# A change to a kernel

A Trainium2 kernel in Tile. Each change is traced through the code before it is run; then its result is given, and at the end why.

## The inputs

From the reference program:

~~~python
kernel_name = 'mk_decoder_preln_d2_seqx_r4_3b2358'
~~~

The reference program's inputs, by name, type and shape:

~~~text
x: float32 [16, 112, 512]
ctx_2048: float32 [16, 375, 512]
mask_BxSx4224_bf0: bool [16, 112, 1056]
L0_attn_weight_qkv: float32 [768, 512]
L0_attn_weight_proj: float32 [512, 512]
L0_xattn_ln_w: float32 [512]
L0_xattn_ln_b: float32 [512]
L0_xattn_wq: float32 [2048, 512]
L0_xattn_wq_scale: float32 []
L0_xattn_q_in_scale: float32 [512]
L0_xattn_wqx: float32 [2048, 512]
L0_xattn_wqx_scale: float32 []
L0_xattn_qx_in_scale: float32 [512]
L0_xattn_wk: float32 [1024, 512]
L0_xattn_wk_scale: float32 []
L0_xattn_k_in_scale: float32 [512]
L0_xattn_wv: float32 [1024, 512]
L0_xattn_wv_scale: float32 []
L0_xattn_v_in_scale: float32 [512]
L0_xattn_w_kv_x: float32 [2048, 512]
L0_xattn_qln_w: float32 [128]
L0_xattn_qln_b: float32 [128]
L0_xattn_kln_w: float32 [128]
L0_xattn_kln_b: float32 [128]
L0_xattn_qxln_w: float32 [128]
L0_xattn_qxln_b: float32 [128]
L0_xattn_kxln_w: float32 [128]
L0_xattn_kxln_b: float32 [128]
L0_xattn_wproj: float32 [512, 4096]
L0_xattn_proj_w_scale: float32 []
L0_xattn_proj_in_scale: float32 []
L0_xattn_proj_smooth: float32 [4096]
L0_ffn_gate_w: float32 [512, 8]
L0_ffn_w1: float32 [8, 512, 448]
L0_ffn_w2: float32 [8, 448, 512]
L0_ffn_w3: float32 [8, 512, 448]
L0_ffn_sw1: float32 [512, 448]
L0_ffn_sw2: float32 [448, 512]
L0_ffn_sw3: float32 [512, 448]
L0_ffn_expert_bias: float32 [8]
L1_attn_Wq: float32 [512, 512]
L1_attn_bq: float32 [512]
L1_attn_Wk: float32 [512, 512]
L1_attn_bk: float32 [512]
L1_attn_Wv: float32 [512, 512]
L1_attn_bv: float32 [512]
L1_attn_Wo: float32 [512, 512]
L1_attn_bo: float32 [512]
L1_xattn_wq: float32 [512, 512]
L1_xattn_wk: float32 [512, 512]
L1_xattn_wv: float32 [512, 512]
L1_xattn_wo: float32 [512, 512]
L1_ffn_W_up: float32 [2048, 512]
L1_ffn_W_gate: float32 [2048, 512]
L1_ffn_W_down: float32 [512, 2048]
~~~

## The kernel

This version passes the check below. Parts that the changes do not touch are left out, as marked.

~~~python
import math
from contextlib import ExitStack, contextmanager
import concourse.bass as bass
import concourse.tile as tile
from concourse import mybir
from concourse._compat import with_exitstack
from concourse.masks import make_identity
F32 = mybir.dt.float32
F32R = mybir.dt.float32r
BF16 = mybir.dt.bfloat16
U16 = mybir.dt.uint16
I32 = mybir.dt.int32
# ... lines 13 to 17 left out
P = 128
B, S, D = 16, 112, 512
SC = 375
CC = 125
NCH = 3
KC = D // P
# ... lines 24 to 26 left out
E, HID = 8, 448
HC = 112
MOE_WIDTHS = (KC * HID, KC * HID, 4 * D)
MT = (2 * B * S + E * (P - 1)) // P
# ... lines 31 to 33 left out
EPS = 1e-5
# ... lines 35 to 42 left out
class Ctx:
    @contextmanager
    def stage(self, name, **banks):
        pool = lambda n, **kw: self.tc.tile_pool(name=n, bufs=1, reuse_waits="tile", **kw)
        with pool(f"ps_{name}", space=PSUM) as self.psum, pool(name) as wk:
            self.banks = banks
            yield wk
def chunks(slot, at, c, n, rows=P):
    return slot[:rows, at : at + c * n].rearrange("p (c n) -> p c n", c=c)
def new_piece(k, what, dt=F32):
    return k.wpool.tile([P, PIECE], dt, tag="w", name=f"w_{what}", bufs=PIECES)
def load_piece(k, what, src):
    piece = new_piece(k, what)
    k.nc.sync.dma_start(out=piece[:, : src.shape[-1]], in_=src)
    return piece
def load_pieces(k, what, src, widths):
    pieces, at = [], 0
# ... lines 60 to 63 left out
def row_stats(k, rows, t):
    nc, n = k.nc, len(rows)
    st = k.small.tile([t, n, 6], F32, tag="bn_st", name="bn_st")
    mv = k.small.tile([t, n, 2], F32, tag="bn_mv", name="bn_mv")
    rs = k.small.tile([t, n], F32, tag="bn_rs", name="bn_rs")
# ... lines 69 to 73 left out
def normalize(k, dst, src, mv, rs, i):
    k.nc.vector.tensor_scalar(
        dst, src, mv[:, i, 0:1], rs[:, i : i + 1], ALU.subtract, ALU.mult
    )
def transposed(k, src, t):
    ps = k.psum.tile([P, KC, t], F32, tag="tr", name="ps_xt", bufs=k.banks["tr"])
    for c in range(KC):
        k.nc.tensor.transpose(ps[:, c, :], src[:, c * P : (c + 1) * P], k.ident[:t, :t])
    return ps
def block_xt(k, wk, rows, t):
    nc = k.nc
    xt = wk.tile([P, KC, len(rows) * t], F32, tag="xt", name="xt", bufs=1)
    mv, rs = row_stats(k, rows, t)
    for i, r in enumerate(rows):
        xn = wk.tile([t, D], F32, tag="xn", name="xn", bufs=2)
# ... lines 89 to 91 left out
class NarrowQuad:
    def __init__(self, k, wk, t, q, keys, v, dst, scale):
        self.k, self.wk, self.t, self.q, self.keys, self.v = k, wk, t, q, keys, v
        self.dst, self.scale = dst, scale
    def scores(self):
        k, nc, t, wk = self.k, self.k.nc, self.t, self.wk
        ps = k.psum.tile([t, 4, 512], F32, tag="quad", name="ps_s", bufs=1)
# ... lines 99 to 115 left out
        self.pr = []
        for r in range(4):
            sums = k.small.tile([t, 4], F32, tag="nq_s", name="nq_s")
            pr = wk.tile([t, 4, t], F32, tag="pr", name="pr", bufs=6)
            for j in range(4):
                nc.scalar.activation(
                    pr[:, j, :], ps[:, j, r * t : (r + 1) * t], AF.Exp, bias=mx[:, j, r : r + 1],
                    scale=self.scale, accum_out=sums[:, j : j + 1],
# ... lines 124 to 127 left out
    def transpose_probs(self, r):
        k, nc, t = self.k, self.k.nc, self.t
        ps = k.psum.tile([t, 4, t], F32, tag="tr", name="ps_pt", bufs=1)
        for j in range(4):
            nc.tensor.transpose(ps[:, j, :], self.pr[r][:, j, :], k.ident[:t, :t])
        self.pt = self.wk.tile([t, 4, t], F32, tag="ptt", name="ptt", bufs=2)
        nc.scalar.copy(self.pt, ps)
    def values(self, r):
        k, nc, t = self.k, self.k.nc, self.t
        if r == 0:
            self.av = k.psum.tile([P, 4, t], F32, tag="acc", name="ps_av", bufs=1)
        for j in range(4):
            nc.tensor.matmul(
                self.av[32 * j : 32 * j + 32, r, :], self.v(r, j), self.pt[:, j, :],
                start=True, stop=True,
            )
        if r == 3:
            nc.vector.tensor_copy(self.dst, self.av)
def narrow_attention(k, blocks):
    for step in blocks[0].before():
        step()
    todo, after = [], []
    for i, block in enumerate(blocks):
        todo += blocks[i + 1].before() if i + 1 < len(blocks) else []
        for group in range(block.groups):
            share = -(-len(todo) // (block.groups - group))
            quad = block.quad(group)
            quad.scores()
            for r in range(4):
                for _ in range(share // 4 + (r < share % 4)):
                    if todo:
                        todo.pop(0)()
                if r == 0 and after:
                    after.pop(0)()
                quad.transpose_probs(r)
                quad.values(r)
            after.append(lambda block=block, group=group: block.after(group))
    after.pop(0)()
# ... lines 166 to 176 left out
def out_rows(k, at, w, i, t, nk=KC):
    po = k.psum.tile([t, D], F32, tag="mm", name="ps_o", bufs=k.banks["mm"])
# ... lines 179 to 183 left out
class Attn0Block:
    def __init__(self, k, wk, first, groups):
        self.k, self.wk, self.first, self.groups = k, wk, first, groups
        self.rows = chunks(new_piece(k, "rows"), 0, GB, D)
        for i in range(groups):
            n = first + i
            k.nc.scalar.dma_start(
                out=self.rows[:, i, :], in_=k.a["x_sb"][n * P : (n + 1) * P, :]
            )
        self.rows = [self.rows[:, i, :] for i in range(groups)]
        self.at = {}
    def before(self):
        k, wk, nc, n = self.k, self.wk, self.k.nc, self.groups * P
        w0, w1, _ = k.weights["attn0"]
# ... lines 198 to 204 left out
        def wide(dst, w):
            ps = k.psum.tile([P, 512], F32, tag="mm", name="ps_q", bufs=2)
            for c in range(KC):
                nc.tensor.matmul(ps[:, :n], w[:, c], self.xt[:, c, :n], start=c == 0, stop=c == 3)
            nc.vector.tensor_copy(dst, ps[:, :n])
        def queries(g):
            wide(self.qt[:, g, :n], wq[:, :, g * P : (g + 1) * P])
        def values(i):
            pv = k.psum.tile([P, P], F32, tag="mm", name="ps_v", bufs=2)
            for c in range(KC):
                nc.tensor.matmul(
                    pv, self.xt[:, c, i * P : (i + 1) * P], wv[:, c, :], start=c == 0, stop=c == 3
                )
            nc.scalar.copy(self.vn[:, i, :], pv)
        return (
            [start, lambda: wide(self.kt[:, :n], wkk)]
            + [lambda g=g: queries(g) for g in range(4)]
            + [lambda i=i: values(i) for i in range(self.groups)]
            + ([lambda: first_weights(k, wk)] if self.first == GB else [])
        )
    def quad(self, i):
        self.at[i] = self.wk.tile([P, KC, P], F32, tag="at", name="at", bufs=2)
        tok = slice(i * P, (i + 1) * P)
# ... lines 228 to 231 left out
    def after(self, i):
        k, n = self.k, self.first + i
        po = out_rows(k, self.at[i], chunks(k.weights["attn0"][2], 0, KC, 512), 0, P)
        k.nc.vector.tensor_tensor(self.rows[i], self.rows[i], po, ALU.add)
        k.nc.sync.dma_start(out=k.x_dram[n * P : (n + 1) * P, :], in_=self.rows[i])
        last = n == B * S // P - 1
        for m in ([n - 1] if n else []) + ([n] if last else []):
            k.nc.sync.dma_start(
                out=k.x[m * P // B : (m + 1) * P // B],
# ... lines 241 to 247 stand in the diff
        mask = causal_mask(k, wk, P)
        m3 = mask.rearrange("p (a b) -> p a b", b=16)
        nc.gpsimd.affine_select(
            out=m3, in_=m3, pattern=[[16, 8], [0, 16]], compare_op=ALU.is_ge, fill=NEG,
            base=15, channel_multiplier=-1,
        )
        mask_to_bf(k, wk, mask)
        narrow_attention(
            k, [Attn0Block(k, wk, i, min(GB, total - i)) for i in range(0, total, GB)]
        )
def scaled_shift(k, dst, src, at):
    k.nc.scalar.activation(
        dst, src, AF.Identity, bias=k.vec[:, at + 1 : at + 2], scale=k.vec[:, at : at + 1]
    )
def rsqrt(k, dst, src, scale, bias):
    nc, n = k.nc, src.free_size()
    nc.gpsimd.tensor_scalar(dst, src, scale, bias, ALU.mult, ALU.add)
# ... lines 265 to 275 stand in the diff
    nc.vector.tensor_tensor(t, y, m, ALU.add)
    nc.gpsimd.tensor_tensor(dst, t, m, ALU.subtract)
class Weights:
    PARTS = {
        "self": (
            (0, 0, 512, 0, True), (1, 0, 256, 4, True), (1, 1024, 256, 8, False),
            (2, 0, 512, None, False),
        ),
        "cross": ((0, 0, 512, 12, True), (1, 0, 512, None, False)),
    }
# ... lines 286 to 302 stand in the diff
        n = heads.shape[1]
        mean = k.small.tile([P, 16], F32, tag="w_mean", name="w_mean")[:, :n]
# ... lines 305 to 327 stand in the diff
def two_parts(k, out, lhs, w, first=True, last=True):
    n = w[0].shape[1]
    for c in range(n):
        for i in range(2):
            k.nc.tensor.matmul(
# ... lines 333 to 377 stand in the diff
        for i in (1, 2):
            two_parts(k, pkv[:, 2 * i - 2 : 2 * i, :], lambda c: xq[:, i, c, :], self.w.get(i))
        self.v = wk.tile([S, 2, P], F32, tag="v", name="v", bufs=4)
        sq = wk.tile([S, 6, P], F32, tag="sq", name="sq", bufs=1)
        var = k.small.tile([S, 6], F32, tag="su_v", name="su_v")
        self.qk = wk.tile([S, 6, P], F32, tag="qk", name="qk", bufs=2)
        nc.scalar.activation(sq[:, :4], pq, AF.Square)
        nc.vector.tensor_reduce(var[:, :4], sq[:, :4], AX.X, ALU.add)
        nc.scalar.activation(sq[:, 4:], pkv[:, :2, :], AF.Square)
        nc.vector.tensor_reduce(var[:, 4:], sq[:, 4:], AX.X, ALU.add)
        rsqrt(k, var, var, 1.0 / P, EPS)
        for at, n, ps in ((0, 4, pq), (4, 2, pkv[:, :2, :])):
            nc.vector.tensor_tensor(
                self.qk[:, at : at + n], ps, bc(var[:, at : at + n].unsqueeze(2), [S, n, P]),
                ALU.mult,
            )
        nc.scalar.copy(self.v, pkv[:, 2:, :])
    def transpose(self):
        k, wk, nc = self.k, self.wk, self.k.nc
# ... lines 397 to 417 stand in the diff
            nc.scalar.activation(
                self.pr[:, h, :], ps[:, h, :], AF.Exp, bias=mx[:, h : h + 1], scale=scale,
                accum_out=sums[:, h : h + 1],
            )
        nc.vector.reciprocal(sums, sums)
# ... lines 423 to 436 stand in the diff
                start=True, stop=True,
            )
        self.o = smooth_fp8(k, wk, av, 4 * self.q)
# ... lines 440 to 446 stand in the diff
    o = wk.tile([P, 4, S], F32R, tag="r8_o", name="r8_o", bufs=2)
# ... lines 448 to 454 stand in the diff
    order, then = [], 0
    for b in range(B):
        order.append((0, b))
        while then < (b - 2) * 11 // 13:
            order.append((1, then))
            then += 1
    order += [(1, b) for b in range(then, B)]
# ... lines 462 to 500 stand in the diff
    mx = k.small.tile([t, 1], F32, tag="ex_m", name="ex_m", bufs=4)
    nc.vector.tensor_reduce(mx, src, AX.X, ALU.max)
    nc.vector.tensor_scalar(mx, mx, -scale, None, ALU.mult)
    nc.scalar.activation(dst, src, AF.Exp, bias=mx, scale=scale, accum_out=sums)
class CrossUnit:
    def __init__(self, k, wk, q, b, w):
        self.k, self.wk, self.q, self.b, self.w = k, wk, q, b, w
        self.xq = wk.tile([P, KC, S], F32R, tag="xq", name="xq", bufs=2)
        k.nc.sync.dma_start(out=self.xq.bitcast(F32), in_=k.xx_dram[b])
        self.ct = wk.tile([P, KC, SC], F32, tag="ct", name="ct", bufs=2)
        k.nc.sync.dma_start(out=self.ct, in_=k.a["ctx_t"][b])
    def normed(self, dst, src):
        k, nc = self.k, self.k.nc
        t, n = src.shape[:2]
        sq = self.wk.tile([P, 4, P], F32, tag="sq", name="sq", bufs=2)[:t, :n]
        var = k.small.tile([P, n], F32, tag=f"cu_v{n}", name="cu_v")[:t]
        nc.scalar.activation(sq, src, AF.Square)
        nc.vector.tensor_reduce(var, sq, AX.X, ALU.add)
        rsqrt(k, var, var, 1.0 / P, EPS)
        nc.vector.tensor_tensor(dst, src, bc(var.unsqueeze(2), [t, n, P]), ALU.mult)
    def queries(self):
        k, wk = self.k, self.wk
        pq = k.psum.tile([S, 4, P], F32, tag="mm", name="ps_q", bufs=3)
        two_parts(k, pq, lambda c: self.xq[:, c, :], self.w.get(0))
        self.qn = wk.tile([S, 4, P], F32, tag="qn", name="qn", bufs=1)
        self.normed(self.qn, pq)
    def keys_values(self, ch):
        k, wk, nc = self.k, self.wk, self.k.nc
        w = chunks(self.w.kv, 0, KC, 512)
        if ch == 0:
            self.kn = wk.tile([CC, NCH, 2, P], F32, tag="kn", name="kn", bufs=1)
            self.vn = wk.tile([CC, NCH, 2, P], F32, tag="vn", name="vn", bufs=2)
        pkv = k.psum.tile([CC, 4, P], F32, tag="mm", name="ps_kv", bufs=3)
        for c in range(KC):
            nc.tensor.matmul(
                pkv, self.ct[:, c, ch * CC : (ch + 1) * CC], w[:, c, :], start=c == 0, stop=c == 3
            )
        self.normed(self.kn[:, ch], pkv[:, 0:2, :])
        nc.scalar.copy(self.vn[:, ch], pkv[:, 2:4, :])
    def transpose(self):
        k, wk, nc = self.k, self.wk, self.k.nc
        self.qt = wk.tile([P, 4, S], F32, tag="qt", name="qt", bufs=2)
        ps = k.psum.tile([P, 4, S], F32, tag="tr", name="ps_t", bufs=2)
        for h in range(4):
            nc.tensor.transpose(ps[:, h, :], self.qn[:, h, :], k.ident[:S, :S])
        scaled_shift(k, self.qt, ps, V_QXLN)
        self.kt = wk.tile([P, 2, SC], F32, tag="kt", name="kt", bufs=2)
        for g in range(2):
            ps = k.psum.tile([P, NCH, CC], F32, tag="tr", name="ps_t", bufs=2)
            for ch in range(NCH):
                nc.tensor.transpose(ps[:, ch, :], self.kn[:, ch, g, :], k.ident[:CC, :CC])
            scaled_shift(k, self.kt[:, g, :], ps.rearrange("p a b -> p (a b)"), V_KXLN)
    def scores(self, heads):
        k, wk, nc = self.k, self.wk, self.k.nc
        if heads[0] == 0:
            self.pr = wk.tile([S, 4, SC], F32, tag="pr", name="pr", bufs=2)
        sums = k.small.tile([S, 2], F32, tag="cx_s", name="cx_s")
        for i, h in enumerate(heads):
            ps = k.psum.tile([S, SC], F32, tag="sc", name="ps_s", bufs=2)
            nc.tensor.matmul(ps, self.qt[:, h, :], self.kt[:, h // 2, :], start=True, stop=True)
            exp_rows(k, self.pr[:, h, :], ps, 1.0 / math.sqrt(P), sums[:, i : i + 1])
        nc.vector.reciprocal(sums, sums)
        for i, h in enumerate(heads):
            pr = self.pr[:, h, :]
            nc.vector.tensor_scalar(pr, pr, sums[:, i : i + 1], None, ALU.mult)
    def transpose_probs(self):
        k, wk, nc = self.k, self.wk, self.k.nc
        self.pt = wk.tile([CC, NCH, 4, S], F32, tag="pt", name="pt", bufs=2)
        for ch in range(NCH):
            ps = k.psum.tile([CC, 4, S], F32, tag="tr", name="ps_pt", bufs=2)
            for h in range(4):
                nc.tensor.transpose(
                    ps[:, h, :], self.pr[:, h, ch * CC : (ch + 1) * CC], k.ident[:S, :S]
                )
            nc.scalar.copy(self.pt[:, ch], ps)
    def values(self):
        k, wk, nc = self.k, self.wk, self.k.nc
        av = k.psum.tile([P, 4, S], F32, tag="sc", name="ps_av", bufs=2)
        for g in range(2):
            for ch in range(NCH):
                nc.tensor.matmul(
                    av[:, 2 * g : 2 * g + 2, :], self.vn[:, ch, g, :],
                    self.pt[:, ch, 2 * g : 2 * g + 2, :], start=ch == 0, stop=ch == NCH - 1,
                )
        self.o = smooth_fp8(k, wk, av, 16 + 4 * self.q)
    def output(self):
        add_output(self.k, self.b, self.o, self.w.get(1))
def stage_fp8_cross(k):
    with k.stage("s2b", mm=3, tr=2, sc=2, acc=1) as wk:
        units = []
        for n in range(4 * B + 2):
            q, b = divmod(n, B)
            new = last = None
            if q < 4:
                if b == 0:
                    w = k.next_w
                new = CrossUnit(k, wk, q, b, w)
                units.append(new)
                new.queries()
                new.keys_values(0)
            if 0 < n <= 4 * B:
                last = units[n - 1]
                last.scores((0, 1))
            if new:
                new.keys_values(1)
            if last:
                last.scores((2, 3))
            if new:
                new.keys_values(2)
            if last:
                last.transpose_probs()
            if n > 1:
                units[n - 2].output()
            if last:
                last.values()
# ... lines 616 to 622 stand in the diff
    nc = k.nc
    gw = wk.tile([P, KC, E], F32, tag="gw", name="gw")
    nc.sync.dma_start(out=gw, in_=k.a["L0_ffn_gate_w"].rearrange("(c p) e -> p c e", p=P))
    bias = wk.tile([S, E], F32, tag="gbias", name="gbias")
    nc.sync.dma_start(out=bias, in_=k.a["gate_bias"].partition_broadcast(S))
    sh = [S, B, E]
    new = lambda n: wk.tile(sh, F32, tag=n, name=n)
    one = lambda n: wk.tile([S, B], F32, tag=n, name=n)
    io, s, bs, c = (new(f"g_{n}") for n in ("io", "s", "bs", "c"))
    m, d = one("g_m"), one("g_d")
# ... lines 633 to 636 left out
    ps = k.psum.tile(sh, F32, tag="acc", name="ps_g", bufs=1)
# ... lines 638 to 645 left out
    nc.vector.tensor_tensor(s, ps, wide(m), ALU.subtract)
# ... lines 647 to 649 left out
    nc.vector.tensor_tensor(s, s, wide(d), ALU.mult)
    nc.vector.tensor_tensor(bs, s, bc(bias.unsqueeze(1), sh), ALU.add)
    hot, gate = [], []
    for i in range(2):
        nc.vector.tensor_reduce(m, bs, AX.X, ALU.max)
        nc.vector.tensor_tensor(c, bs, wide(m), ALU.is_equal)
        nc.vector.scalar_tensor_tensor(c, c, -64.0, io, ALU.mult, ALU.add)
        nc.vector.tensor_reduce(d, c, AX.X, ALU.min)
        eq, g = new(f"g_eq{i}"), one(f"g_g{i}")
        nc.vector.tensor_tensor(eq, c, wide(d), ALU.is_equal)
        if i == 0:
            nc.vector.scalar_tensor_tensor(bs, eq, NEG, bs, ALU.mult, ALU.add)
        nc.vector.tensor_tensor(c, s, eq, ALU.mult)
        nc.vector.tensor_reduce(g, c, AX.X, ALU.add)
        hot.append(eq)
        gate.append(g)
    return hot, gate
def prefix(k, wk, x, n, tag):
    step, i = 1, 0
    while step < n:
        y = wk.tile(list(x.shape), F32, tag=f"{tag}{i % 2}", name=tag)
        k.nc.vector.tensor_copy(y[:, :step], x[:, :step])
        k.nc.vector.tensor_tensor(y[:, step:], x[:, step:], x[:, : n - step], ALU.add)
        x, step, i = y, 2 * step, i + 1
    return x
def routes(k, wk, hot, gate):
    nc = k.nc
    sh = [S, B, E]
    new = lambda n, shape, dt=F32: wk.tile(shape, dt, tag=n, name=n)
    sel = new("g_c", sh)
    nc.vector.tensor_tensor(sel, hot[0], hot[1], ALU.add)
    lower, ones = new("lower", [S, S]), new("ones", [S, S])
# ... lines 682 to 686 left out
    within = k.psum.tile(sh, F32, tag="acc", name="ps_w", bufs=1)
    nc.tensor.matmul(within, lower, sel, start=True, stop=True)
    rank = new("g_s", sh)
    nc.vector.tensor_copy(rank, within)
    per_b = k.psum.tile(sh, F32, tag="acc", name="ps_b", bufs=1)
    nc.tensor.matmul(per_b, ones, sel, start=True, stop=True)
    tot = new("g_tot", sh)
# ... lines 694 to 696 left out
    steps = new("g_st", [S, B])
# ... lines 698 to 700 left out
    over = new("g_over", [S, E, B])
# ... lines 702 to 705 left out
    nt = new("g_nt", [S, E])
    nc.vector.tensor_reduce(nt, over, AX.X, ALU.add)
    end = prefix(k, wk, nt, E, "g_end")
    first = new("g_first", [S, E])
    nc.vector.tensor_tensor(first, end, nt, ALU.subtract)
    tiles = new("g_ti", [S, MT])
    nc.gpsimd.iota(
        tiles, pattern=[[1, MT]], base=0, channel_multiplier=0, allow_small_or_imprecise_dtypes=True
    )
    past = new("g_past", [1, MT, E])
# ... lines 716 to 718 left out
    exp_f, exp_i = new("g_ef", [1, MT]), new("g_ei", [1, MT], I32)
    nc.vector.tensor_reduce(exp_f, past, AX.X, ALU.add)
    nc.vector.tensor_scalar(exp_i, exp_f, E - 1.0, None, ALU.min)
    lane = new("g_lane", [S, P])
# ... lines 723 to 725 left out
    token = new("g_tok", [S, B])
# ... lines 727 to 729 left out
    tab = k.psum.tile([P, 2, MT], F32, tag="acc", name="ps_tab", bufs=1)
    slots = []
    for i in range(2):
        r, f, t, pos = (new(f"g_{n}{i}", [S, B]) for n in "rftp")
        w = new("g_bs", sh)
# ... lines 735 to 742 left out
        slot = new(f"g_slot{i}", [S, B], I32)
        nc.vector.scalar_tensor_tensor(slot, t, float(P), pos, ALU.mult, ALU.add)
        slots.append(slot)
        what = new(f"g_what", [S, B, 2, MT])
        at = what[:, :, 0, :]
# ... lines 748 to 778 left out
def shared_expert(k, wk, xt, g):
# ... lines 780 to 783 left out
    for f in range(4):
        cols = slice(f * HC, (f + 1) * HC)
        p1 = k.psum.tile([HC, NT], F32, tag="sc", name="ps_1", bufs=2)
        p3 = k.psum.tile([HC, NT], F32, tag="mm", name="ps_3", bufs=3)
# ... lines 788 to 797 left out
        po = k.psum.tile([S, D], F32, tag="mm", name="ps_o", bufs=3)
# ... lines 799 to 810 left out
    p1 = k.psum.tile([P, HID], F32, tag="sc", name="ps_1", bufs=2)
    p3 = k.psum.tile([P, HID], F32, tag="mm", name="ps_3", bufs=3)
# ... lines 813 to 818 left out
    nc.scalar.activation(sl, p1, AF.Silu, scale=gate)
# ... lines 820 to 824 left out
    ps = k.psum.tile([HC, 4, P], F32, tag="tr", name="ps_ht", bufs=2)
# ... lines 826 to 829 left out
    po = k.psum.tile([P, D], F32, tag="mm", name="ps_y", bufs=3)
# ... lines 831 to 835 left out
def stage_moe(k):
    nc = k.nc
    with k.stage("s3", mm=3, tr=2, sc=2, acc=1) as wk:
        xt = wk.tile([P, KC, B * S], F32, tag="xts", name="xts")
        for g in range(NB):
            rows = [k.x[:, g * GB + i, :] for i in range(GB)]
            mv, rs = row_stats(k, rows, S)
            for i in range(GB):
                b = g * GB + i
                xn = wk.tile([P, D], F32, tag="row", name="xn", bufs=5)[:S]
# ... lines 846 to 849 left out
        idx, weight, slots, expert = routes(k, wk, hot, gate)
        for g in range(NB // 2):
            shared_expert(k, wk, xt, g)
        for j in range(MT):
            e = nc.sync.value_load(expert[:, j : j + 1], min_val=0, max_val=E - 1)
            src = k.a["moe_w"][bass.ds(e, 1)].rearrange("o p n -> (o p) n")
# ... lines 856 to 863 left out
        for what in ("attn1", "cross1"):
# ... lines 865 to 870 left out
class Attn1Block:
    def __init__(self, k, wk, g, rows):
        self.k, self.wk, self.g, self.groups, self.bias = k, wk, g, GB, rows
        self.at = {}
    def before(self):
        k, wk, nc = self.k, self.wk, self.k.nc
# ... lines 877 to 886 left out
            ps = k.psum.tile([P, NT], F32, tag="mm", name="ps_q", bufs=2)
# ... lines 888 to 895 left out
        def values(i):
            self.vn[i] = wk.tile([S, D], F32, tag="vn", name="vn", bufs=7)
            pv = out_rows(k, self.xt, wv, i, S)
            nc.vector.tensor_tensor(self.vn[i], pv, self.bias[:, 0, :], ALU.add)
# ... lines 900 to 906 left out
        self.at[i] = self.wk.tile([P, KC, S], F32, tag="at", name="at", bufs=2)
# ... lines 908 to 924 left out
def stage_cross1(k):
    nc = k.nc
    wq, wkk, wv, wo = (chunks(w, 0, KC, D) for w in k.weights["cross1"])
    scale = 1.0 / math.sqrt(D)
    with k.stage("s5", mm=3, tr=2, sc=2, acc=1) as wk:
        k.ternary.scales(wk)
        todo = [(q, m) for q in (0, 1) for m in range(3)]
        for g in range(NB):
# ... lines 933 to 937 left out
                    pp = k.psum.tile([P, NT], F32, tag="mm", name="ps_p", bufs=3)
# ... lines 939 to 944 left out
            for i in range(GB):
# ... lines 946 to 957 left out
                ps = k.psum.tile([S, SC + S], F32, tag="sc", name="ps_s", bufs=2)
# ... lines 959 to 966 left out
                pr = wk.tile([S, SC + S], F32, tag="pr", name="pr", bufs=2)
# ... lines 968 to 971 left out
                pt = k.psum.tile([CC, 4, S], F32, tag="tr", name="ps_pt", bufs=2)
# ... lines 973 to 980 left out
                av = k.psum.tile([P, KC, S], F32, tag="acc", name="ps_av", bufs=1)
                for f in range(KC):
                    cols = slice(f * P, (f + 1) * P)
# ... lines 984 to 990 left out
                at = wk.tile([P, KC, S], F32, tag="at", name="at", bufs=2)
# ... lines 992 to 994 left out
class Ternary:
    def __init__(self, k, pool):
        self.k, self.w = k, {}
        self.sums = pool.tile([P, 3, FQ], F32, tag="t_sums", name="t_sums")
        self.s = pool.tile([P, 3], F32, tag="t_s", name="t_s")
        self.half = pool.tile([P, 2, 3], F32, tag="t_half", name="t_half")
    def part(self, q, m):
        return self.k.a["ffn_w"][q][:, PIECE * m : PIECE * (m + 1)]
# ... lines 1003 to 1012 left out
        pt = self.k.psum.tile([P, 3], F32, tag="acc", name="ps_tot", bufs=1)
# ... lines 1014 to 1026 left out
def halves(k, hi, lo, x):
    k.nc.scalar.copy(hi, x)
    k.nc.vector.tensor_tensor(lo, x, hi.bitcast(F32), ALU.subtract)
def stage_ffn(k):
    nc, t = k.nc, k.ternary
    with k.stage("s6", mm=3, tr=2, sc=2, acc=1) as wk:
        todo = [(q, m) for q in (2, 3) for m in range(3)]
        for g in range(NB):
            rows = [k.x[:, g * GB + i, :] for i in range(GB)]
            xt = wk.tile([P, 2, KC, NT], F32R, tag="xt", name="xt", bufs=2)
            mv, rs = row_stats(k, rows, S)
            for i, r in enumerate(rows):
                xn = wk.tile([S, D], F32, tag="xn", name="xn", bufs=2)
                normalize(k, xn, r, mv, rs, i)
                ps = k.psum.tile([P, KC, S], F32, tag="sc", name="ps_xt", bufs=2)
                for c in range(KC):
                    nc.tensor.transpose(ps[:, c, :], xn[:, c * P : (c + 1) * P], k.ident[:S, :S])
                tok = slice(i * S, (i + 1) * S)
                halves(k, xt[:, 0, :, tok], xt[:, 1, :, tok], ps)
            out = [
                k.psum.tile([S, D], F32, tag="mm" if i < 3 else "acc", name="ps_o", bufs=3 if i < 3 else 1)
                for i in range(GB)
            ]
            def down(n, h):
                q, f = divmod(n, 4)
                wd = chunks(t.w[q, 2], 0, 4, D)
                for i in range(GB):
                    for part in range(2):
                        nc.tensor.matmul(
                            out[i], h[:, part, i * S : (i + 1) * S], wd[:, f, :],
                            start=n == 0 and part == 0, stop=n == 4 * FQ - 1 and part == 1,
                        )
            for n in range(4 * FQ):
                q, f = divmod(n, 4)
                if todo and f == 0:
                    for m in range(3):
                        w = wk.tile([P, 2048], F32, tag="tern", name="tern", bufs=2)
                        t.load(wk, *todo.pop(0), w)
                cols = slice(f * P, (f + 1) * P)
                pu = k.psum.tile([P, NT], F32, tag="sc", name="ps_u", bufs=2)
                pg = k.psum.tile([P, NT], F32, tag="tr", name="ps_g", bufs=2)
                for m, pp in enumerate((pu, pg)):
                    w = chunks(t.w[q, m], 0, KC, 512)
                    for c in range(KC):
                        for part in range(2):
                            nc.tensor.matmul(
                                pp, w[:, c, cols], xt[:, part, c, :],
                                start=c == 0 and part == 0, stop=c == 3 and part == 1,
                            )
                sl = wk.tile([P, NT], F32, tag="sl", name="sl", bufs=2)
                nc.scalar.activation(sl, pu, AF.Silu, scale=t.s[:, 0:1])
                hf = wk.tile([P, NT], F32, tag="hf", name="hf", bufs=2)
                nc.vector.scalar_tensor_tensor(hf, pg, t.s[:, 1:2], sl, ALU.mult, ALU.mult)
# ... lines 1080 to 1085 left out
            for i in range(GB):
                b = g * GB + i
                xo = wk.tile([S, D], F32, tag="xo", name="xo", bufs=2)
                nc.vector.scalar_tensor_tensor(
                    xo, out[i], t.s[:S, 2:3], k.x[:, b, :], ALU.mult, ALU.add
                )
                nc.sync.dma_start(out=k.out[b], in_=xo)
STAGES = (
# ... lines 1094 to 1097 left out
def program(ctx: ExitStack, tc: tile.TileContext, a, out):
    nc = tc.nc
    k = Ctx()
    k.tc, k.nc, k.a, k.out, k.weights = tc, nc, a, out, {}
    const = ctx.enter_context(tc.tile_pool(name="const", bufs=1))
    k.wpool = ctx.enter_context(tc.tile_pool(name="weights", bufs=1))
    k.small = ctx.enter_context(tc.tile_pool(name="small", bufs=3))
    dram = ctx.enter_context(tc.tile_pool(name="dram", bufs=1, space=DRAM))
    k.x_dram = dram.tile([B * S, D], F32, tag="x_dram", name="x_dram")
    k.xn_dram = dram.tile([B * S, D], F32, tag="xn_dram", name="xn_dram")
    k.y_dram = dram.tile([MT * P, D], F32, tag="y_dram", name="y_dram")
    k.xq_dram = dram.tile([B, P, 3, KC, S], F32, tag="xq_dram", name="xq_dram")
    k.yx_dram = dram.tile([B, P, KC, S], BF16, tag="yx_dram", name="yx_dram")
# ... lines 1111 to 1123 left out
    k.c_proj = const.tile([P, 1], F32, tag="c_proj", name="c_proj")
    nc.vector.tensor_tensor(
        k.c_proj, k.scal[:, S_PIN : S_PIN + 1], k.scal[:, S_PW : S_PW + 1], ALU.mult
    )
    k.ternary = Ternary(k, const)
    k.x = const.tile([P, B, D], F32, tag="x", name="x")[:S]
    k.minus_half = const.tile([P, 1], F32, tag="mhalf", name="mhalf")
    nc.gpsimd.memset(k.minus_half, -0.5)
    k.q_gain, k.q_bias, k.w_cols = (
        const.tile([P, 16], F32, tag=n, name=n) for n in ("q_gain", "q_bias", "w_cols")
    )
    four = lambda v: v.rearrange("p (v c) -> p v c", v=4)
    for dst, at in ((k.q_gain, V_LNW), (k.q_bias, V_LNB)):
        row = bc(k.vec[:, at : at + KC].unsqueeze(1), [P, 4, KC])
        nc.vector.tensor_tensor(four(dst), four(k.r_ins), row, ALU.mult)
    nc.vector.tensor_tensor(
        four(k.w_cols), four(k.vec[:, V_INS : V_INS + 16]),
# ... lines 1141 to 1148 stand in the diff
    def kxm(w):
        n, kk = w.shape
        return w.T.reshape(kk // P, P, n).transpose(1, 0, 2)
    def pack(*parts):
        return np.concatenate([w.reshape(P, -1) for w in parts], axis=1)
    qkv = i["L0_attn_weight_qkv"].reshape(4, 192, D)
    q0, k0, v0 = (qkv[:, lo:hi].reshape(-1, D) for lo, hi in ((0, 128), (128, 160), (160, 192)))
    q0 = q0.reshape(4, 4, 32, D).transpose(1, 0, 2, 3).reshape(D, D)
    o0 = i["L0_attn_weight_proj"].reshape(D, 4, 4, 32).transpose(0, 2, 1, 3).reshape(D, D)
# ... lines 1158 to 1167 left out
    def cross_w(q):
        kv = np.concatenate([four(wkv[:1024], q), four(wkv[1024:], q)])
        at = 2048 + 512 * q
        return pack(kxm(four(i["L0_xattn_wqx"], q)), kxm(kv), kxm(wproj[:, at : at + 512]))
    def ffn_w(q):
        return pack(kxm(four(up, q)), kxm(four(gate, q)), kxm(down[:, 512 * q : 512 * (q + 1)]))
    cols = [i["L0_xattn_ln_w"], i["L0_xattn_ln_b"]]
    cols += [i[f"L0_xattn_{n}_in_scale"] for n in ("q", "k", "v", "qx")]
    cols += [i[f"L0_xattn_{n}ln_{x}"] for n in ("q", "k", "qx", "kx") for x in "wb"]
    cols += [i["L0_xattn_proj_smooth"], i["L1_attn_bq"], i["L1_attn_bk"]]
    scalars = ("wq_scale", "wk_scale", "wv_scale", "wqx_scale", "proj_in_scale", "proj_w_scale")
    got = {
        "x_sb": i["x"].transpose(1, 0, 2).reshape(B * S, D),
# ... lines 1181 to 1186 left out
        "vecs": np.concatenate([v.reshape(-1, P).T for v in cols], axis=1),
# ... lines 1188 to 1191 left out
    for what, names in (("attn1", "attn_W"), ("cross1", "xattn_w")):
        got[f"{what}_w"] = np.stack([kxm(i[f"L1_{names}{n}"]).reshape(P, -1) for n in "qkvo"])
    def expert_w(w1, w3, w2):
        w2 = np.pad(w2.reshape(4, HC, D).transpose(1, 0, 2), ((0, P - HC), (0, 0), (0, 0)))
# ... lines 1196 to 1201 left out
def kernel(**inputs):
# ... lines 1203 to 1205 left out
    arrays = laid_out({n: np.asarray(v) for n, v in inputs.items()})
# ... lines 1207 to 1211 left out
    out = nc.dram_tensor("out", (B, S, D), F32, kind="ExternalOutput").ap()
# ... lines 1213 to 1216 left out
~~~

## The check

Each version is built for the chip and then run in the instruction-level simulator with its race detector on. The run must end, and the outputs must be finite and agree with the reference within bounds. A version can fail by a data race, a semaphore race, a deadlock, NaN or inf, wrong values, a read of memory that it has not written, or a refusal by the build. The simulator fills memory that was never written with NaN and refuses most reads of bytes that still belong to an earlier tile. Tile gives a tile its slot at its first write; tiles of one tag take their slots in the order in which the code first writes them, while other ready work may be reordered; a deadlock over slots is found when the kernel is built.

## Change 1, to the kernel above

~~~diff
--- before.py
+++ after.py
@@ -241,7 +241,7 @@
                 in_=k.x_dram[m * P : (m + 1) * P, :].rearrange("(s b) d -> s b d", b=B),
             )
 def first_weights(k, wk):
-    k.next_w = [Weights(k, "self", 0, wk)]
+    k.next_w = [Weights(k, "self", 0, wk).step(12)]
 def stage_attn0(k):
     nc, total = k.nc, B * S // P
     with k.stage("s1", mm=2, tr=1, acc=1, quad=4) as wk:
@@ -265,11 +265,11 @@
     nc.gpsimd.tensor_tensor(
         dst, dst, bc(k.minus_half[: dst.shape[0]], [dst.shape[0], n]), ALU.pow
     )
-def round_fp8(k, wk, y, dst):
+def round_fp8(k, wk, y, dst, tag="r8"):
     nc = k.nc
     n = y.shape[1]
-    m = wk.tile([P, n, S], BF16, tag="r8_m", name="r8_m", bufs=2)
-    t = wk.tile([P, n, S], BF16, tag="r8_t", name="r8_t", bufs=2)
+    m = wk.tile([P, n, S], BF16, tag=f"{tag}_m", name="r8_m", bufs=2)
+    t = wk.tile([P, n, S], BF16, tag=f"{tag}_t", name="r8_t", bufs=2)
     nc.vector.tensor_scalar(y, y, FP8_MAX, -FP8_MAX, ALU.min, ALU.max)
     nc.vector.tensor_scalar(m.bitcast(U16), y.bitcast(U16), 0x7F80, None, ALU.bitwise_and)
     nc.vector.tensor_scalar(m, m, 2.0**-6, 1.5 * 2.0**4, ALU.max, ALU.mult)
@@ -286,17 +286,27 @@
     def __init__(self, k, what, q, wk):
         self.parts, self.raw = self.PARTS[what], 2 if what == "cross" and q else 3
         src = k.a[f"{what}_w"][q].rearrange("p (m n) -> p m n", n=PIECE)
+        self.hi, self.lo, self.todo = {}, {}, []
         if what == "cross":
-            self.kv = load_piece(k, "kv", src[:, 1])
-            for c in range(4):
-                self.center(k, self.kv[:, 512 * c : 512 * c + 256])
-        self.hi, self.lo = [], []
+            self.todo.append((0, lambda: self.keys_values(k, src[:, 1])))
         for n, m in enumerate((0, 2) if what == "cross" else range(3)):
-            self.hi.append(new_piece(k, what, F32R))
-            self.lo.append(new_piece(k, what, F32R))
             for part in self.parts:
                 if part[0] == n:
-                    self.part(k, wk, src[:, m], *part)
+                    for first in range(0, 4 * part[2], 512):
+                        self.todo.append(
+                            (n, lambda m=m, part=part, first=first: self.part(
+                                k, wk, what, src[:, m], first, *part
+                            ))
+                        )
+    def keys_values(self, k, src):
+        self.kv = load_piece(k, "kv", src)
+        for c in range(4):
+            self.center(k, self.kv[:, 512 * c : 512 * c + 256])
+    def step(self, count, pieces=3):
+        while count and self.todo and self.todo[0][0] < pieces:
+            self.todo.pop(0)[1]()
+            count -= 1
+        return self
     @staticmethod
     def center(k, w):
         nc, heads = k.nc, w.rearrange("p (h d) -> p h d", d=P)
@@ -305,23 +315,22 @@
         nc.vector.tensor_reduce(mean, heads, AX.X, ALU.add)
         nc.vector.tensor_scalar(mean, mean, 1.0 / P, None, ALU.mult)
         nc.vector.tensor_tensor(heads, heads, bc(mean.unsqueeze(2), [P, n, P]), ALU.subtract)
-    def part(self, k, wk, src, n, at, width, scale, centered):
+    def part(self, k, wk, what, src, first, n, at, width, scale, centered):
         nc = k.nc
-        for first in range(0, 4 * width, 512):
-            raw = wk.tile([P, 512], F32, tag="raw", name="raw", bufs=self.raw)
-            cols = slice(at + first, at + first + 512)
-            nc.sync.dma_start(out=raw, in_=src[:, cols])
-            for i in range(0, 512, width):
-                c = (first + i) // width
-                col = k.c_proj if scale is None else k.w_cols[:, scale + c : scale + c + 1]
-                nc.scalar.activation(
-                    raw[:, i : i + width], raw[:, i : i + width], AF.Copy, scale=col
-                )
-            if centered:
-                self.center(k, raw)
-            hi, lo = self.hi[n][:, cols], self.lo[n][:, cols]
-            nc.scalar.copy(hi, raw)
-            nc.gpsimd.tensor_tensor(lo, raw, hi.bitcast(F32), ALU.subtract)
+        if n not in self.hi:
+            self.hi[n], self.lo[n] = new_piece(k, what, F32R), new_piece(k, what, F32R)
+        raw = wk.tile([P, 512], F32, tag="raw", name="raw", bufs=self.raw)
+        cols = slice(at + first, at + first + 512)
+        nc.sync.dma_start(out=raw, in_=src[:, cols])
+        for i in range(0, 512, width):
+            c = (first + i) // width
+            col = k.c_proj if scale is None else k.w_cols[:, scale + c : scale + c + 1]
+            nc.scalar.activation(raw[:, i : i + width], raw[:, i : i + width], AF.Copy, scale=col)
+        if centered:
+            self.center(k, raw)
+        hi, lo = self.hi[n][:, cols], self.lo[n][:, cols]
+        nc.scalar.copy(hi, raw)
+        nc.gpsimd.tensor_tensor(lo, raw, hi.bitcast(F32), ALU.subtract)
     def get(self, part):
         n, at, width = self.parts[part][:3]
         return [chunks(w, at, 4, width) for w in (self.hi[n], self.lo[n])]
@@ -333,45 +342,58 @@
                 out, lhs(c), w[i][:, c, :], start=first and c == 0 and i == 0,
                 stop=last and c == n - 1 and i == 1,
             )
-def quantize(k, wk, b):
-    nc = k.nc
-    x = k.x[:, b, :]
-    st = k.small.tile([S, 6], F32, tag="qz_st", name="qz_st")
-    mv = k.small.tile([S, 2], F32, tag="qz_mv", name="qz_mv")
-    rs = k.small.tile([S, 1], F32, tag="qz_rs", name="qz_rs")
-    nc.vector.bn_stats(st, x)
-    nc.vector.bn_aggr(mv, st)
-    rsqrt(k, rs, mv[:, 1:2], 1.0 + EPS, EPS * EPS)
-    xn = wk.tile([S, D], F32, tag="xn", name="xn", bufs=2)
-    nc.vector.tensor_scalar(xn, x, mv[:, 0:1], rs, ALU.subtract, ALU.mult)
-    ps = transposed(k, xn, S)
-    xq = wk.tile([P, 3, KC, S], F32R, tag="xq", name="xq", bufs=3)
-    for first, n in ((0, 2), (2, 1), (3, 1)):
-        y = wk.tile([P, n * KC, S], BF16, tag="r8_y", name="r8_y", bufs=3)
-        for i in range(n * KC):
-            at = KC * first + i
-            nc.scalar.activation(
-                y[:, i, :], ps[:, i % KC, :], AF.Identity, bias=k.q_bias[:, at : at + 1],
-                scale=k.q_gain[:, at : at + 1],
-            )
-        if first < 3:
+class Quantized:
+    def __init__(self, k, wk, b):
+        self.k, self.wk, self.b = k, wk, b
+    def normalize(self):
+        k, nc = self.k, self.k.nc
+        x = k.x[:, self.b, :]
+        st = k.small.tile([S, 6], F32, tag="qz_st", name="qz_st")
+        mv = k.small.tile([S, 2], F32, tag="qz_mv", name="qz_mv")
+        rs = k.small.tile([S, 1], F32, tag="qz_rs", name="qz_rs")
+        nc.vector.bn_stats(st, x)
+        nc.vector.bn_aggr(mv, st)
+        rsqrt(k, rs, mv[:, 1:2], 1.0 + EPS, EPS * EPS)
+        self.xn = self.wk.tile([S, D], F32, tag="xn", name="xn", bufs=1)
+        nc.vector.tensor_scalar(self.xn, x, mv[:, 0:1], rs, ALU.subtract, ALU.mult)
+    def scaled(self):
+        k, wk, nc = self.k, self.wk, self.k.nc
+        ps = transposed(k, self.xn, S)
+        self.y = []
+        for first, n in ((0, 2), (2, 1), (3, 1)):
+            y = wk.tile([P, n * KC, S], BF16, tag=f"y_{first}", name="y", bufs=1)
+            for i in range(n * KC):
+                at = KC * first + i
+                nc.scalar.activation(
+                    y[:, i, :], ps[:, i % KC, :], AF.Identity, bias=k.q_bias[:, at : at + 1],
+                    scale=k.q_gain[:, at : at + 1],
+                )
+            self.y.append(y)
+        nc.sync.dma_start(out=k.yx_dram[self.b], in_=y)
+    def rounded(self):
+        k, wk = self.k, self.wk
+        xq = wk.tile([P, 3, KC, S], F32R, tag="xq", name="xq", bufs=2)
+        for first, n in ((0, 2), (2, 1)):
             to = xq[:, first : first + n].rearrange("p v c s -> p (v c) s")
-            round_fp8(k, wk, y, to)
-        else:
-            nc.sync.dma_start(out=k.yx_dram[b], in_=y)
-    nc.sync.dma_start(out=k.xq_dram[b], in_=xq.bitcast(F32))
+            round_fp8(k, wk, self.y[first // 2], to, "q8")
+        k.nc.sync.dma_start(out=k.xq_dram[self.b], in_=xq.bitcast(F32))
+        return xq
+def quantized(k, wk, b):
+    xq = wk.tile([P, 3, KC, S], F32R, tag="xq_again", name="xq", bufs=2)
+    k.nc.sync.dma_start(out=xq.bitcast(F32), in_=k.xq_dram[b])
     return xq
 def quantize_cross(k, wk, b):
-    y = wk.tile([P, KC, S], BF16, tag="r8_y", name="r8_y", bufs=3)
+    y = wk.tile([P, KC, S], BF16, tag="r8_y", name="r8_y", bufs=2)
     k.nc.sync.dma_start(out=y, in_=k.yx_dram[b])
-    xq = wk.tile([P, KC, S], F32, tag="xqx", name="xqx", bufs=2)
+    xq = wk.tile([P, KC, S], F32, tag="xqx", name="xqx", bufs=1)
     round_fp8(k, wk, y, xq)
     k.nc.sync.dma_start(out=k.xx_dram[b], in_=xq)
 class SelfUnit:
-    def __init__(self, k, wk, q, b, w, xq):
-        self.k, self.wk, self.q, self.b, self.w, self.xq = k, wk, q, b, w, xq
-    def project(self):
-        k, wk, nc, xq = self.k, self.wk, self.k.nc, self.xq
+    def __init__(self, k, wk, q, b):
+        self.k, self.wk, self.q, self.b = k, wk, q, b
+    def project(self, w, xq):
+        k, wk, nc = self.k, self.wk, self.k.nc
+        self.w = w
         pq = k.psum.tile([S, 4, P], F32, tag="mm", name="ps_q", bufs=3)
         two_parts(k, pq, lambda c: xq[:, 0, c, :], self.w.get(0))
         pkv = k.psum.tile([S, 4, P], F32, tag="mm", name="ps_kv", bufs=3)
@@ -397,21 +419,21 @@
         self.qt = wk.tile([P, 4, S], F32, tag="qt", name="qt", bufs=2)
         self.kt = wk.tile([P, 2, S], F32, tag="kt", name="kt", bufs=2)
         for dst, h0, n, at in ((self.qt, 0, 4, V_QLN), (self.kt, 4, 2, V_KLN)):
-            ps = k.psum.tile([P, n, S], F32, tag="tr", name="ps_t", bufs=2)
+            ps = k.psum.tile([P, n, S], F32, tag="sc", name="ps_t", bufs=k.banks["sc"])
             for h in range(n):
                 nc.tensor.transpose(ps[:, h, :], self.qk[:, h0 + h, :], k.ident[:S, :S])
             scaled_shift(k, dst, ps, at)
     def scores(self):
         k, wk, nc = self.k, self.wk, self.k.nc
         scale = 1.0 / math.sqrt(P)
-        ps = k.psum.tile([S, 4, S], F32, tag="sc", name="ps_s", bufs=2)
+        ps = k.psum.tile([S, 4, S], F32, tag="sc", name="ps_s", bufs=k.banks["sc"])
         for h in range(4):
             nc.tensor.matmul(
                 ps[:, h, :], self.qt[:, h, :], self.kt[:, h // 2, :], start=True, stop=True
             )
         mx = k.small.tile([S, 4], F32, tag="su_m", name="su_m")
         sums = k.small.tile([S, 4], F32, tag="su_s", name="su_s")
-        self.pr = wk.tile([S, 4, S], F32, tag="pr", name="pr", bufs=3)
+        self.pr = wk.tile([S, 4, S], F32, tag="pr", name="pr", bufs=2)
         nc.vector.tensor_reduce(mx, ps, AX.X, ALU.max)
         nc.vector.tensor_scalar(mx, mx, -scale, None, ALU.mult)
         for h in range(4):
@@ -423,14 +445,14 @@
         nc.gpsimd.tensor_tensor(self.pr, self.pr, bc(sums.unsqueeze(2), [S, 4, S]), ALU.mult)
     def transpose_probs(self):
         k, wk, nc = self.k, self.wk, self.k.nc
-        ps = k.psum.tile([S, 4, S], F32, tag="tr", name="ps_pt", bufs=2)
+        ps = k.psum.tile([S, 4, S], F32, tag="sc", name="ps_pt", bufs=k.banks["sc"])
         for h in range(4):
             nc.tensor.transpose(ps[:, h, :], self.pr[:, h, :], k.ident[:S, :S])
         self.pt = wk.tile([S, 4, S], F32, tag="pt", name="pt", bufs=2)
         nc.scalar.copy(self.pt, ps)
     def values(self):
         k, wk, nc = self.k, self.wk, self.k.nc
-        av = k.psum.tile([P, 4, S], F32, tag="sc", name="ps_av", bufs=2)
+        av = k.psum.tile([P, 4, S], F32, tag="sc", name="ps_av", bufs=k.banks["sc"])
         for g in range(2):
             nc.tensor.matmul(
                 av[:, 2 * g : 2 * g + 2, :], self.v[:, g, :], self.pt[:, 2 * g : 2 * g + 2, :],
@@ -440,7 +462,7 @@
     def output(self):
         add_output(self.k, self.b, self.o, self.w.get(3))
 def smooth_fp8(k, wk, av, h0):
-    y = wk.tile([P, 4, S], BF16, tag="r8_y", name="r8_y", bufs=3)
+    y = wk.tile([P, 4, S], BF16, tag="r8_y", name="r8_y", bufs=2)
     k.nc.vector.tensor_tensor(
         y, av, bc(k.r_smooth[:, h0 : h0 + 4].unsqueeze(2), [P, 4, S]), ALU.mult
     )
@@ -448,7 +470,8 @@
     round_fp8(k, wk, y, o)
     return o
 def add_output(k, b, o, w):
-    acc = k.psum.tile([S, D], F32, tag="acc", name="ps_acc", bufs=1)
+    tag = "acc" if "acc" in k.banks else "sc"
+    acc = k.psum.tile([S, D], F32, tag=tag, name="ps_acc", bufs=k.banks[tag])
     two_parts(k, acc, lambda h: o[:, h, :], w)
     k.nc.vector.tensor_tensor(k.x[:, b, :], k.x[:, b, :], acc, ALU.add)
 def self_order():
@@ -462,39 +485,43 @@
     return order + [(q, b) for q in (2, 3) for b in range(B)]
 def stage_fp8_self(k):
     nc = k.nc
-    with k.stage("s2a", mm=3, tr=2, sc=2, acc=1) as wk:
-        units, weights, order = [], k.next_w, self_order()
+    with k.stage("s2a", mm=3, tr=1, sc=4) as wk:
+        order = self_order()
         total = len(order)
-        for n in range(total + 3):
-            at = lambda i: units[n - i] if 0 <= n - i < total else None
-            if n < total:
-                q, b = order[n]
-                if q == 0:
-                    xq = quantize(k, wk, b)
-                else:
-                    xq = wk.tile([P, 3, KC, S], F32R, tag="xq", name="xq", bufs=3)
-                    nc.sync.dma_start(out=xq.bitcast(F32), in_=k.xq_dram[b])
-                units.append(SelfUnit(k, wk, q, b, weights[q], xq))
-                units[n].project()
-            if at(1):
-                at(1).scores()
-            if at(2):
-                at(2).transpose_probs()
-            if at(3):
-                at(3).output()
-                if n == 4:
-                    weights.append(Weights(k, "self", 1, wk))
-                q, b = order[n - 3]
-                if b == B - 1 and q < 3:
-                    weights.append(
-                        Weights(k, "self", q + 2, wk) if q < 2 else Weights(k, "cross", 0, wk)
-                    )
-                if q == 2:
-                    quantize_cross(k, wk, b)
-            if at(2):
-                at(2).values()
-            if at(0):
-                at(0).transpose()
+        units = [SelfUnit(k, wk, q, b) for q, b in order]
+        inputs = {n: Quantized(k, wk, b) for n, (q, b) in enumerate(order) if q == 0}
+        weights = k.next_w + [Weights(k, "self", q, wk) for q in (1, 2, 3)]
+        weights.append(Weights(k, "cross", 0, wk))
+        last = [order.index((q, B - 1)) for q in range(4)]
+        def at(n):
+            return units[n] if 0 <= n < total else None
+        with k.tc.manual_schedule(engines={mybir.EngineType.PE}):
+            for n in range(-2, total + 4):
+                if n + 2 in inputs:
+                    inputs[n + 2].normalize()
+                if n + 1 in inputs:
+                    inputs[n + 1].scaled()
+                if n >= -1 and n + 1 < total:
+                    new = inputs[n + 1].rounded() if n + 1 in inputs else quantized(k, wk, order[n + 1][1])
+                if at(n):
+                    units[n].project(weights[order[n][0]], xq)
+                xq = new if n >= -1 else None
+                if at(n - 1):
+                    units[n - 1].transpose()
+                if at(n - 2):
+                    units[n - 2].scores()
+                if at(n - 3):
+                    units[n - 3].transpose_probs()
+                if at(n - 4):
+                    units[n - 4].output()
+                if at(n - 3):
+                    units[n - 3].values()
+                weights[1].step(3)
+                for q in range(3):
+                    if n >= last[q]:
+                        weights[q + 2].step(3, 3 if n >= last[q] + 4 else 1 + (q < 2))
+                if at(n - 4) and order[n - 4][0] == 2:
+                    quantize_cross(k, wk, order[n - 4][1])
         k.next_w = weights[-1]
 def exp_rows(k, dst, src, scale, sums):
     nc, t = k.nc, dst.shape[0]
@@ -616,7 +643,7 @@
             if new:
                 new.transpose()
             if b == 2 and q < 3:
-                k.next_w = Weights(k, "cross", q + 1, wk)
+                k.next_w = Weights(k, "cross", q + 1, wk).step(9)
             if b == 2 and q == 3:
                 k.weights["shared"] = load_pieces(k, "shared", k.a["shared_w"], MOE_WIDTHS)
 def gates(k, wk, xts):
@@ -1141,8 +1168,9 @@
         bc(k.scal[:, S_WQ : S_WQ + 4].unsqueeze(2), [P, 4, KC]), ALU.mult,
     )
     k.weights["attn0"] = load_pieces(k, "attn0", a["attn0_w"], (2048, 1024, 2048))
-    for stage in STAGES:
-        stage(k)
+    with tc.manual_schedule(engines={mybir.EngineType.SP}):
+        for stage in STAGES:
+            stage(k)
 def laid_out(i):
     import numpy as np
     c = np.ascontiguousarray
~~~

### Trace

1. Hunks in order.
   - `first_weights`: adds `.step(12)`.
   - `round_fp8`: gains a tag argument, so "q8_m/t" joins "r8_m/t".
   - `Weights`: becomes a list of deferred closures; pieces (tag "w") are made at first use.
   - `quantize`: split into `normalize`, `scaled`, `rounded`; "xn" drops to 1 buffer, "y_0/2/3" has 1, "xq" has 2, and "xq_again" has 2.
   - `SelfUnit`: `w` and `xq` now arrive in `project`; PSUM tags move to "sc".
   - `add_output`: "acc" if the stage has it, else "sc".
   - `stage_fp8_self`: new software pipeline, PE in manual order.
   - `stage_fp8_cross`: `.step(9)`.
   - `program`: every stage runs with SP in manual order.

2. Chunk counts. "self" has 2048/512=4, 1024/512=2, 2 and 4 chunks, 12 in all, and `step(12)` with `pieces=3` runs all. "cross" has kv plus 4 plus 4, which is 9, and `step(9)` runs all. Columns and `c = (first + i) // width` match the removed loop. The closures bind `m`, `part` and `first` as defaults; `src` is fixed per object. The values are the same.

3. Weight timing in s2a. `self_order` gives (1,0) at index 5, (0,15) at 25, (1,15) at 31, (2,15) at 47 and (3,15) at 63. `weights[1].step(3)` at n=-2,-1,0,1 completes 12 before `project` at n=5. From n=25 `weights[2]` takes 3, 3, 2 chunks limited to pieces 0 and 1, whose predecessors (self 0) were last read by `project` at n=25. Piece 2 waits until n=29, where `units[25].output()` comes earlier in the code. It is complete at n=30, and the first use is n=32. `weights[4]` at n=47 needs three pieces and self 2 has freed four. These are written before they are read.

4. PSUM in s2a: mm 3 + tr 1 + sc 4 = 8 banks, each tile at most 2 KiB. `project` drops its "mm" tiles after copies. Within one trip the "sc" tiles are written in order transpose, scores, transpose_probs, acc, values, each read by ACT or DVE without later PE work. PE order makes no cycle there.

5. Does `xn` with one buffer lock up? `normalize(n+2)` is coded before `scaled(n+1)`, which reads the older xn. DVE is not in manual order, and the older xn's transposes depend only on earlier work, so the later `tensor_scalar` merely waits. "v" (4 buffers) is live from n to n+3; "qk", "qt" and "pr" (2) are each read one trip later. These fit.

6. Space in s2a, bytes per partition: raw 6144, xn 2048, y 3584, xq 10752, q8 7168, xq_again 10752, r8_y 1792, r8_m/t 3584, xqx 1792, v 4096, sq 3072, qk 6144, qt 3584, kt 1792, pr 3584, pt 3584, r8_o 3584: 77056. `k.x` adds 32768. A piece is 2048 fp32, 8192 bytes. The count PIECES stands in a line left out, but it can be bounded. `stage_ffn` reads `t.w[q, m]` for q in 0..3 and m in 0..2 in every g, which points to 12 live pieces. The SBUF page of the Trainium skill gives about 208 KiB usable, 212992 bytes. The old s2a sums to 73728, and with 13 pieces 106496+32768+73728 is already 212992 with no byte left for constants and `small`. So the passing code implies 12. New total: 98304+32768+77056=208128, leaving 4864 for the identity (512), vectors and small statistics, which look like about 3 KiB. It fits, narrowly.

7. Now SP in manual order, in s1. Is a DMA that waits for a slot ahead of one which that slot's release needs? Pieces live in s1: attn0 three (its output piece is read to the end), rows four, because the list of `Attn0Block(k, wk, i, ...)` is built before `narrow_attention` runs (total 14, GB 4: first = 0, 4, 8, 12). That is 7. Self 0 asks for six more: 13 against 12.

8. Where `first_weights` falls: `block1.before()` gives 1+1+4+4+1=11 steps. Shares in block 0 are 3, 3, 3, 2, so the last step, `first_weights`, runs in group 3 at r=1. `after.pop(0)()` runs at r=0 of the next group: after(0), after(1) and after(2) of block 0 precede it. after(3) is appended at the end of group 3 and pops at block 1, group 0, so its `k.nc.sync.dma_start(out=k.x_dram[...], in_=self.rows[i])` is coded after all twelve raw loads.

9. Run the loads. Chunks 1 to 8 use pieces 0 and 1 (hi, lo): slots 8 to 11 of 12. Chunk 9 makes piece 2: `nc.scalar.copy(hi, raw)` takes slot 12. `lo` is the thirteenth, and its first write, the gpsimd subtract, waits for a free piece. Chunks 10 and 11 load into the other two "raw" buffers (`self.raw` is 3) and also await `lo`. Chunk 12's `nc.sync.dma_start(out=raw, ...)` needs chunk 9's raw buffer, which is released only after that subtract.

10. Which piece could free? The first is block 0's rows, whose last reader is after(3)'s store. Later blocks' rows go later still, and the attn0 output piece is read to the end. That store is on SP, behind chunk 12's load in code order. With SP ordered by hand it cannot pass: chunk 12 load → lo slot → rows release → store → chunk 12 load. Before the change the scheduler could issue the store first. The rows loads go by `k.nc.scalar.dma_start`, but the store does not.

11. Elsewhere: `xq_dram` is stored in `rounded` and reread by `quantized` at least several units later under tracked dependencies; `yx_dram` likewise.

12. Forecast: the arithmetic and the s2a pipeline look sound. The cycle over the thirteenth piece in s1 follows on every schedule if PIECES is 12, the count implied by the space sum. A slot cycle shows when the kernel is built. What remains open is the unprinted count and the exact force of `manual_schedule`.

Verdict before the run: it deadlocks (chance of passing: 30 in 100).

### Result

The version passed the check. It also gave the right result on a Trainium2 chip.

## Why change 1 passed

A near version deadlocked:

~~~text
DeadlockException: Deadlock detected!
Tile w_self_2418 (needed by I-2423, InstTensorTensor from kernel.py::331) is waiting for a slot of tag 'w' of pool 'weights' (bufs=12); all of that tag's slots are held by w_kv_2177, w_self_2206, w_self_2207, w_self_2294, w_self_2295, w_self_2417, w_self_748, w_self_749, w_self_786, w_self_787, w_self_820, w_self_821.
Tile raw_2535 (needed by I-2536, InstDMACopy from kernel.py::322) is waiting for a slot of tag 'raw' (without tag= or offset=, a tile's tag is its name) of pool 's2a' (bufs=3); all of that tag's slots are held by raw_2419, raw_2525, raw_2530.
[cut]
~~~

From that version to this one:

~~~diff
--- before.py
+++ after.py
@@ -287,9 +287,7 @@
         self.parts, self.raw = self.PARTS[what], 2 if what == "cross" and q else 3
         src = k.a[f"{what}_w"][q].rearrange("p (m n) -> p m n", n=PIECE)
+        self.hi, self.lo, self.todo = {}, {}, []
         if what == "cross":
-            self.kv = load_piece(k, "kv", src[:, 1])
-            for c in range(4):
-                self.center(k, self.kv[:, 512 * c : 512 * c + 256])
-        self.hi, self.lo, self.todo = {}, {}, []
+            self.todo.append((0, lambda: self.keys_values(k, src[:, 1])))
         for n, m in enumerate((0, 2) if what == "cross" else range(3)):
             for part in self.parts:
@@ -301,4 +299,8 @@
                             ))
                         )
+    def keys_values(self, k, src):
+        self.kv = load_piece(k, "kv", src)
+        for c in range(4):
+            self.center(k, self.kv[:, 512 * c : 512 * c + 256])
     def step(self, count, pieces=3):
         while count and self.todo and self.todo[0][0] < pieces:
@@ -518,5 +520,5 @@
                 for q in range(3):
                     if n >= last[q]:
-                        weights[q + 2].step(3, 3 if n >= last[q] + 4 else 2)
+                        weights[q + 2].step(3, 3 if n >= last[q] + 4 else 1 + (q < 2))
                 if at(n - 4) and order[n - 4][0] == 2:
                     quantize_cross(k, wk, order[n - 4][1])
@@ -642,5 +644,5 @@
                 new.transpose()
             if b == 2 and q < 3:
-                k.next_w = Weights(k, "cross", q + 1, wk).step(8)
+                k.next_w = Weights(k, "cross", q + 1, wk).step(9)
             if b == 2 and q == 3:
                 k.weights["shared"] = load_pieces(k, "shared", k.a["shared_w"], MOE_WIDTHS)
@@ -1167,6 +1169,7 @@
     )
     k.weights["attn0"] = load_pieces(k, "attn0", a["attn0_w"], (2048, 1024, 2048))
-    for stage in STAGES:
-        stage(k)
+    with tc.manual_schedule(engines={mybir.EngineType.SP}):
+        for stage in STAGES:
+            stage(k)
 def laid_out(i):
     import numpy as np
~~~

The tightest place is tag "w", twelve slots by the message's `bufs=12`. Two full self weights fill it: six pieces each.

In the near version `self.kv = load_piece(k, "kv", src[:, 1])` ran in the constructor, and the stage builds `Weights(k, "cross", 0, wk)` before its loop. The message lists `w_kv_2177`, six pieces from self 0 and five of self 1; `w_self_2418`, likely self 1's last `lo`, is the thirteenth. Unit (1, 0) needs it in `output` at n=9. Self 0 is still read by projections up to n=25 and outputs up to n=29, behind that in the hand-ordered PE stream. Nothing frees a slot.

This version defers kv with `self.todo.append((0, lambda: self.keys_values(k, src[:, 1])))`; its first step is at n=47. There `project` of the last self 2 unit frees four pieces, and `1 + (q < 2)` limits cross to piece 0: kv, `hi`, `lo`, three slots. The earlier limit of 2 would ask for five before self 2's output piece goes at n=51.

That a slot is taken at first write is the check's rule; the count is the message's. SP ordering was added too, and its share in the cure is not isolated by any run.

The trace in hindsight. Step 10 went wrong: "chunk 12 load → lo slot → rows release → store → chunk 12 load". The chain in steps 7 to 9 matches the code: three attn0 pieces, four rows pieces and six self pieces make 13 against 12, and `bufs=12` confirms step 6's inference. But step 10 treated block 0's rows as the only piece that could free, while the first two attn0 pieces are last read in the last block's `before()`, which waits for nothing on SP. The build passed, so that cycle does not form. Step 12 named the exact force of `manual_schedule` as open, yet step 10 had already called the cycle closed. Step 12's own claim that the cycle "follows on every schedule if PIECES is 12" is false as well: the count is 12 and the version passed.

What the printed code did support was step 3: self 1 runs its twelve chunks by n=1, and cross at n=47 wanted three pieces of four freed. That step was correct, but it did not ask what an eagerly loaded kv would have done, nor why the limit for `q == 2` is 1.

To carry over. When weights for several phases share one tag, count the live pieces at each first write and last reader, including a piece loaded in a constructor. Do not call a slot cycle closed before every holder of the tag is checked, including pieces whose last reader waits for nothing on the engine ordered by hand.
